# A change to a kernel

A Trainium2 kernel in raw Bass. Each change is traced through the code before it is run; then its result is given, and at the end why.

## The inputs

From the reference program:

~~~python
kernel_name = 'mk_early_fusion_embed_d2_tok_img256_r4_55a93a'
~~~

The reference program's inputs, by name, type and shape:

~~~text
x: float32 [16, 3, 96, 96]
x_txt: int32 [16, 512]
L0_tok_W: float32 [64, 768]
L0_tok_b: float32 [64]
L0_txt_W: float32 [50257, 64]
L0_attn_norm_g: float32 [64]
L0_attn_norm_b: float32 [64]
L0_attn_wq: float32 [64, 64]
L0_attn_bq: float32 [64]
L0_attn_wk: float32 [64, 64]
L0_attn_bk: float32 [64]
L0_attn_wv: float32 [64, 64]
L0_attn_bv: float32 [64]
L0_attn_w1: float32 [64, 128]
L0_attn_b1: float32 [128]
L0_attn_w2: float32 [128, 64]
L0_attn_b2: float32 [64]
L0_attn_fnorm_g: float32 [64]
L0_attn_fnorm_b: float32 [64]
L0_ffn_gate_w: float32 [64, 8]
L0_ffn_gate_b: float32 [8]
L0_ffn_w1: float32 [8, 64, 256]
L0_ffn_b1: float32 [8, 256]
L0_ffn_w2: float32 [8, 256, 64]
L0_ffn_b2: float32 [8, 64]
L1_attn_W_qkv: float32 [192, 64]
L1_attn_b_qkv: float32 [192]
L1_attn_kln_w: float32 [16, 1, 4]
L1_attn_kln_b: float32 [16, 1, 4]
L1_attn_vln_w: float32 [16, 1, 4]
L1_attn_vln_b: float32 [16, 1, 4]
L1_attn_W_proj: float32 [64, 64]
L1_attn_b_proj: float32 [64]
L1_ffn_Wr: float32 [64, 8]
L1_ffn_br: float32 [8]
L1_ffn_ln_g: float32 [8, 64]
L1_ffn_ln_b: float32 [8, 64]
L1_ffn_W1: float32 [8, 64, 256]
L1_ffn_b1: float32 [8, 256]
L1_ffn_W2: float32 [8, 256, 64]
L1_ffn_b2: float32 [8, 64]
~~~

## The kernel

This version passes the check below. Parts that the changes do not touch are left out, as marked.

~~~python
from contextlib import ExitStack
import concourse.bass as bass
from concourse import mybir
F32 = mybir.dt.float32
F32R = mybir.dt.float32r
BF16 = mybir.dt.bfloat16
I32 = mybir.dt.int32
ALU = mybir.AluOpType
ACT = mybir.ActivationFunctionType
AX = mybir.AxisListType.X
P = 128
NB, N_IMG, N_TXT, D = 16, 36, 512, 64
N = N_IMG + N_TXT
SLOTS = 5
IMG = 4
TXT = N_TXT // P
NPAD = SLOTS * P
KC = 6
E = 8
F_ATTN = 128
F_MOE = 256
J = F_MOE // P
# ... lines 23 to 28 left out
LEFT = 2 * P
RIGHT = N - LEFT
POS = 8
PERIOD = 32
SIDES = (RIGHT, LEFT)
ODD = 3 * P
FIRST = (0, RIGHT)
XT3 = 8
TURNED = SLOTS + 1
GROUPS = ((0, 1, 2), (3, 4, 5), (6, 7, 8), (9, 10), (11,), (12,), (13,), (14,), (15,))
GMAX = 3
GATE_AT, COUNT_AT = 320, 320
PARTS = 3
UNITS = 3
XL, YO = 4, 3
# ... lines 44 to 49 stand in the diff
           mixed=12, weighted=5, norm4=3, kvnorm=3, fold=3, resid2=11, norm5=4, route_a=11, route_b=6)
class Steps:
    def __init__(self, engine, sem, name, b, done=0):
        self.engine, self.sem, self.name = engine, sem, name
# ... lines 54 to 63 left out
def in_order(stages, moved, others=()):
    plan = []
    for when, name in stages:
        for b in range(NB):
            plan.append((when + b * PERIOD + moved.get((name, b), 0), len(plan), name, b))
    for when, name, k in others:
        plan.append((when + moved.get((name, k), 0), -1, name, k))
    return [(name, b) for _, _, name, b in sorted(plan)]
def group_of(b):
    for g, members in enumerate(GROUPS):
        if b in members:
            return g, b == members[-1]
# ... lines 76 to 82 stand in the diff
    def take(self, pe, banks, sem, value):
        before = {self.reader[k] for k in banks if k in self.reader}
        for s, v in before:
            pe.wait_ge(s, v)
        for k in banks:
            self.reader[k] = (sem, value)
def early_fusion_kernel(nc, i, out):
    with ExitStack() as ctx:
        def sb(name, shape, dt=F32):
            return ctx.enter_context(nc.sbuf_tensor(name, shape, dt))
        def pair(name, shape, dt=F32, depth=2):
            return [sb(f"{name}{k}", shape, dt) for k in range(depth)]
        sems = {}
        def sem(name):
            if name not in sems:
                sems[name] = ctx.enter_context(nc.semaphore(name))
            return sems[name]
        psum = ctx.enter_context(nc.psum_tensor("psum", [P, 8 * 512], F32))
        def bank(k, n=1):
            return psum[:, 512 * k:512 * (k + n)]
# ... lines 103 to 105 left out
        H = sb("H", [P, NB, SLOTS, D])
# ... lines 107 to 111 left out
        fw1 = scratch[:, E * F_MOE:2 * E * F_MOE]
# ... lines 113 to 116 left out
        ident = w["ident"]
        tri_b, ones_b, ones_img = (sb(n, [P, P], BF16) for n in ("tri_b", "ones_b", "ones_img"))
        eps_t = sb("eps_t", [P, 2])
        split = {}
        wr_both = sb("wr_both", [P, 2 * E], F32R)
        split["wr"] = (wr_both[:, 0:E], wr_both[:, E:2 * E])
        for name, cols in (("ew1", E * F_MOE), ("fw1", E * F_MOE)):
            split[name] = (sb(name + "_hi", [P, cols], F32R), sb(name + "_lo", [P, cols], F32R))
        bq, bk, bv = sb("bq", [P, 1]), sb("bk", [P, 1]), sb("bv", [P, D])
        fb1 = sb("fb1", [P, E * J])
# ... lines 127 to 144 left out
        qst, kh, kl = (pair(n, [P, 2 * ODD], F32R) for n in ("qst", "kh", "kl"))
# ... lines 146 to 160 left out
        at0 = E * RIGHT
# ... lines 162 to 171 left out
        def both(k):
            return bank(k, 2).rearrange("p (h n) -> p h n", h=2)[:, :, 0:RIGHT]
        def by_slot(k, n):
            return bank(k)[:, 0:SLOTS * n].rearrange("p (s n) -> p s n", s=SLOTS)
        def by_side(a, n):
            return a.rearrange("p (h n) -> p h n", h=2)[:, :, 0:n]
        def at(s):
            return s % 2 * ODD + s // 2 * P
        TURN, BACK, WIDE, SCORE, MIX, LOW = (0,), (1,), (2, 3), (4, 5), (6,), (7,)
# ... lines 181 to 188 left out
                  (146.25, "scores3"), (149.75, "scores4"), (155.5, "attend_b"), (162.25, "attend_c"), (168.25, "o_turn"), (181, "t2"),
                  (189.25, "ffn1"), (195, "ffn2"), (207, "y_turn"), (268.5, "t3"), (273.75, "gate"), (288.75, "count"))
        ACT_ONE = ((50.25, "roots1"), (97, "stack1"), (101.5, "q_high"), (106.5, "k_high"), (130.5, "relu0"), (133.75, "relu1"),
                   (137.5, "relu2"), (143.25, "relu3"), (154.25, "relu4"), (161.75, "o_copy"), (180.75, "stack2"),
# ... lines 193 to 199 stand in the diff
        DVE_MOVED = {}
# ... lines 201 to 213 stand in the diff
        MIDDLE = ["fln_b", "fln_g", "fb1", "wkv", "kv_b", "ak", "av", "diag"]
        LATE = [n for n in w if n not in EARLY + MIDDLE + ["ids", "tok_w", "tok_b", "ident"]]
        EARLY_BY_SP = 12
        EARLY_IN, MIDDLE_IN, LATE_IN = 16 * len(EARLY), 16 * (len(MIDDLE) + 1), 16 * (len(LATE) + 1)
        B_STEPS = [(e, c, t) for c, t in ((0, 3), (3, 2), (5, 4), (9, 2)) for e in range(E)]
        NU = len(B_STEPS)
        NEEDED_UNITS = (2 * E, 3 * E, NU)
        def piece(start, *shape):
            size = 1
            for k in shape:
                size *= k
            v = scratch[:, start:start + size]
            if len(shape) == 2:
                return v.rearrange("p (a c) -> p a c", a=shape[0])
# ... lines 228 to 255 stand in the diff
        lg_pair = sb("lg_pair", [P, SLOTS, 2 * E])
        oh2, ex, qq = sb("oh2_", [P, SLOTS, E]), sb("ex", [P, SLOTS]), sb("qq", [P, SLOTS])
# ... lines 258 to 263 stand in the diff
        def weighted_scale(engine, b):
            st = Steps(engine, sem("weighted"), "weighted", b)
            engine.wait_ge(sem(f"y_in{b % 2}"), 16 * SLOTS * (b // 2 + 1))
            engine.wait_ge(sem("top_w"), 4)
            if b >= 1:
                engine.wait_ge(sem("mixed"), (b - 1) * PER["mixed"] + 2)
            st(engine.tensor_tensor(yg[b % 2][:], yg[b % 2][:], bc(top_w[:, b, :], D), ALU.mult))
        def weighted_limits(engine, b):
            st = Steps(engine, sem("weighted"), "weighted", b, 1)
            y = yg[b % 2]
            st(engine.tensor_scalar(above, y[:], FMAX, 1.0e4, ALU.is_gt, ALU.mult))
            st(engine.tensor_scalar(term, y[:], -FMAX, 1.0e4, ALU.is_lt, ALU.mult))
        def weighted_mask(engine, b):
            st = Steps(engine, sem("weighted"), "weighted", b, 3)
            st(engine.tensor_scalar(good.bitcast(I32), yg[b % 2][:], 0.0, 0.0, ALU.mult, ALU.is_equal))
            st.sync()
            st(engine.tensor_tensor(term, above, term, ALU.subtract))
            st.close()
# ... lines 282 to 306 stand in the diff
            pool.wait_ge(sem("euler"), 1)
            pool.wait_ge(sem("norm2a"), NB * PER["norm2a"])
            pool.wait_ge(sem("norm2b"), NB * PER["norm2b"])
            def gather_y(b, slots):
# ... lines 311 to 314 left out
                for s in slots:
                    rows = P if s < TXT else N_IMG
# ... lines 317 to 331 left out
            def input_added(b):
                pool.wait_ge(sem("norm4"), (b + 1) * PER["norm4"])
                pool.tensor_tensor(H[:, b], H[:, b], x4[b % 2][:, 0:SLOTS, :], ALU.add).then_inc(sem("input_added"), 1)
            def second_share(b):
                pool.wait_ge(sem("route_a"), (b + 1) * PER["route_a"])
                if b >= 1:
# ... lines 338 to 351 stand in the diff
        def pe_second(pe, first_experts):
            NARROW, TURN2, TOKENS = (0,), (1,), (0, 1)
            def t4(b):
                banks.take(pe, TURN2, sem("xs4"), b + 1)
                pe.wait_ge(sem("norm4"), (b + 1) * PER["norm4"])
                turn_pairs(pe, x4[b % 2], 1).then_inc(sem("t4"), 1)
            def kv(b):
                banks.take(pe, TOKENS, sem("kv_b"), b + 1)
                pe.wait_ge(sem("xs4"), b + 1)
                pairs_by(pe, 0, xs4[b % 2], w["wkv"]).then_inc(sem("kv_prod"), 1)
            def gram(b):
                banks.take(pe, NARROW, sem("gram_s"), b + 1)
                pe.wait_ge(sem("kvnorm"), (b + 1) * PER["kvnorm"])
                for s in range(SLOTS):
                    rows = P if s < TXT else N_IMG
                    last = pe.matmul(bank(0)[0:D + 1, 0:D + 1], kvn[0:rows, s, 0, :], kvn[0:rows, s, 1, :], start=(s == 0), stop=(s == IMG))
                last.then_inc(sem("gram"), 1)
            def gains_k(b):
                banks.take(pe, NARROW, sem("p1_s"), b + 1)
                pe.wait_ge(sem("gram_s"), b + 1)
                pe.matmul(bank(0)[0:D + 1, 0:D], gram_s, ak[:], start=True, stop=True).then_inc(sem("p1"), 1)
            def gains_v(b):
                banks.take(pe, NARROW, sem("kv_s"), b + 1)
                pe.wait_ge(sem("p1_s"), b + 1)
                pe.matmul(bank(0)[0:D, 0:D], p1_s, av[:], start=True, stop=True).then_inc(sem("p2"), 1)
            def by_q(b):
                banks.take(pe, NARROW, sem("a_s"), b + 1)
                pe.wait_ge(sem("kv_s"), b + 1)
                pe.matmul(bank(0)[0:D, 0:D + 1], kv_s, w["l1_wq"][:], start=True, stop=True).then_inc(sem("p3"), 1)
            def by_proj(b):
                banks.take(pe, NARROW, sem("fold"), (b + 1) * PER["fold"])
# ... lines 383 to 385 left out
                pe.matmul(bank(0)[:, 2 * D:3 * D], a_s[:, D:D + 1].to_broadcast([D, P]), w["wp"][:], start=True, stop=True).then_inc(sem("p4"), 1)
            def proj(b):
                banks.take(pe, NARROW, sem("pre"), b + 1)
# ... lines 389 to 427 stand in the diff
                down(n)
            def t8(b):
# ... lines 430 to 441 stand in the diff
            def roots4(b):
                act.wait_ge(sem("mixed"), (b + 1) * PER["mixed"])
                if b >= 2:
                    act.wait_ge(sem("norm4"), (b - 2) * PER["norm4"] + 1)
                act.activation(sd2[b % 2][:], mv1[b % 2][:, :, 1], ACT.Sqrt, bias=eps_t[:, 0:1]).then_inc(sem("roots4"), 1)
# ... lines 447 to 449 left out
            def roots5(b):
                act.wait_ge(sem("resid2"), (b + 1) * PER["resid2"])
                if b >= 2:
                    act.wait_ge(sem("norm5"), (b - 1) * PER["norm5"])
                act.activation(sd1[b % 2][:, 0, :], mv2[b % 2][:, :, 1], ACT.Sqrt, bias=eps_t[:, 0:1])
                act.activation(sd1[b % 2][:, 1, :], mv2[b % 2][:, :, 1], ACT.Sqrt, bias=eps_t[:, 1:2], scale=1.0 + EPS).then_inc(sem("roots5"), 1)
            def stack4(b):
                act.wait_ge(sem("t4"), b + 1)
                if b >= 2:
                    act.wait_ge(sem("proj"), b - 1)
                act.activation(xs4[b % 2][:, 0:RIGHT], bank(1)[:, 0:RIGHT], ACT.Identity).then_inc(sem("xs4"), 1)
# ... lines 461 to 465 left out
            def gelu_proj(b):
                act.wait_ge(sem("pre"), b + 1)
                if b >= 1:
                    act.wait_ge(sem("resid2"), (b - 1) * PER["resid2"] + 1)
                act.activation(gel[:], pre[:], ACT.Gelu).then_inc(sem("gelu_proj"), 1)
# ... lines 471 to 492 stand in the diff
            def copy_w8(b):
                act.wait_ge(sem("t8"), b + 1)
                if b >= 2:
                    act.wait_ge(sem("share_out"), 16 * (b - 1))
                act.activation(w8t[b % 2], bank(1)[0:E * SLOTS, 0:P], ACT.Identity).then_inc(sem("w8t"), 1)
            table = dict(first_experts, roots4=roots4, roots_kv=roots_kv, roots5=roots5, stack4=stack4, square=square, gelu_proj=gelu_proj, stack5_even=stack5_even, stack5_odd=stack5_odd, copy_w8=copy_w8, gelu=gelu)
            for name, b in in_order(ACT_TWO, ACT_MOVED, units(MOE, GELU_LAG, "gelu") + expert_units(B_START, B_STEP, NU, ((0, "b_stack"), (1.5, "b_relu")))):
                table[name](b)
        def dve_second(dve, first_experts):
            def second_ready(_):
# ... lines 503 to 508 left out
                dve.tensor_reduce(flat, gap[:].rearrange("p b s e -> p (b s) e"), AX, ALU.add).then_inc(sem("top_w"), 1)
# ... lines 510 to 514 left out
                dve.tensor_tensor(top_w[:, :, IMG:SLOTS], ratio_w[:, :, 0:1], kept[:, :, 0:1], ALU.mult).then_inc(sem("top_w"), 1)
# ... lines 516 to 548 left out
            def kv_b(b):
# ... lines 550 to 552 left out
                dve.tensor_tensor(kvt, bank(0, 2)[:, 0:SLOTS * 2 * D].rearrange("p (s c) -> p s c", s=SLOTS), bs(w["kv_b"][:], SLOTS), ALU.add).then_inc(sem("kv_b"), 1)
            def sum_squares(b):
# ... lines 555 to 557 left out
                dve.tensor_reduce(ssq, groups(ksq), AX, ALU.add).then_inc(sem("ssq"), 1)
# ... lines 559 to 573 left out
            def copy_out(name, product, dst, src):
                def f(b):
                    dve.wait_ge(sem(product), b + 1)
                    dve.tensor_copy(dst, src).then_inc(sem(name), 1)
                return f
            def own_heads(b):
                dve.wait_ge(sem("p2"), b + 1)
                dve.tensor_tensor(kv_s, bank(0)[0:D, 0:D], w["heads"][:], ALU.mult).then_inc(sem("kv_s"), 1)
            def add_input(b):
                dve.wait_ge(sem("p3"), b + 1)
                dve.tensor_tensor(a_s, bank(0)[0:D, 0:D + 1], w["eye"][:], ALU.add).then_inc(sem("a_s"), 1)
            def fold(b):
# ... lines 586 to 589 left out
                if b >= 1:
                    dve.wait_ge(sem("proj"), b)
# ... lines 592 to 596 left out
            def pre_bias(b):
                dve.wait_ge(sem("proj"), b + 1)
                if b >= 1:
                    dve.wait_ge(sem("gelu_proj"), b)
                dve.tensor_tensor(pre[:], by_slot(0, D), bs(fold_b, SLOTS), ALU.add).then_inc(sem("pre"), 1)
# ... lines 602 to 608 left out
            def resid2_stats(b):
                st = Steps(dve, sem("resid2"), "resid2", b, 1)
                shared.take(dve, ("stats",), sem("resid2"), (b + 1) * PER["resid2"])
                if b >= 2:
                    dve.wait_ge(sem("norm5"), (b - 1) * PER["norm5"])
                norm_stats(dve, st, H[:, b], mv2[b % 2])
                st.close()
            def norm5(b):
                st = Steps(dve, sem("norm5"), "norm5", b)
                shared.take(dve, ("rs", "zt"), sem("norm5"), b * PER["norm5"] + 4)
# ... lines 619 to 622 left out
                if b >= 1:
                    dve.wait_ge(sem("t5"), b)
                st(dve.reciprocal(rs[:], sd1[b % 2][:]))
                st(dve.tensor_tensor(zt[:], H[:, b], bc(mv2[b % 2][:, :, 0], D), ALU.subtract))
                st.sync()
                st(dve.tensor_tensor(ratio[b % 2][:], sd1[b % 2][:, 1, :], rs[:, 0, :], ALU.mult))
# ... lines 629 to 638 stand in the diff
                low5(b, 1)
            def first_of_largest(st, dst):
                st(dve.tensor_reduce(qq[:], eq[:], AX, ALU.max))
                st.sync()
                st(dve.tensor_tensor(dst, eq[:], bc(qq[:], E), ALU.is_equal))
                st.sync()
            def route_logits(b):
# ... lines 646 to 649 left out
                if b >= 1:
                    dve.wait_ge(sem("share"), b)
                st(dve.tensor_tensor(lg_pair[:], by_slot(1, 2 * E), bc(ratio[b % 2][:], 2 * E), ALU.mult))
# ... lines 653 to 666 left out
            def route_next(b):
# ... lines 668 to 674 left out
            def route_second(b):
                st = Steps(dve, sem("route_b"), "route_b", b)
                dve.wait_ge(sem("share"), b + 1)
# ... lines 678 to 680 left out
                st(dve.tensor_scalar(qq[:], ex[:], 1.0, None, ALU.add))
                st.sync()
                st(dve.reciprocal(qq[:], qq[:]))
            def route_shares(b):
                st = Steps(dve, sem("route_b"), "route_b", b, 5)
                if b >= 2:
                    dve.wait_ge(sem("t8"), b - 1)
                dve.tensor_tensor(oh2[:], oh2[:], bc(ex[:], E), ALU.mult).then_inc(sem("route_c"), 1)
                dve.wait_ge(sem("route_c"), 2 * b + 1)
                dve.tensor_tensor(oh2[:], oh2[:], oh1[:], ALU.add).then_inc(sem("route_c"), 1)
                dve.wait_ge(sem("route_c"), 2 * b + 2)
                to = w8[b % 2][:].rearrange("p e s -> p s e")
                dve.tensor_tensor(to[:, 0:3, :], oh2[:, 0:SLOTS:2, :], bc(qq[:, 0:SLOTS:2], E), ALU.mult)
# ... lines 694 to 722 stand in the diff
        def unit_rows(u):
            e, c, t = B_STEPS[u]
            return e * CP + c * P, t
        def load_unit(sp, u):
# ... lines 727 to 738 left out
        def _(sp):
# ... lines 740 to 747 left out
            sp.dma_start(fw1, i["fw1"]).then_inc(sem("middle_in"), 16)
# ... lines 749 to 758 left out
            for k in range(XT3):
                sp.wait_ge(sem(f"scattered{k}"), 16 * SLOTS * NB // XT3)
            sp.wait_ge(sem("out_zeroed"), 16 * E)
            sp.wait_ge(sem("resid"), NB * PER["resid"])
# ... lines 763 to 770 left out
        def _(pool):
            pool.dma_start(w["ids"][:], i["ids"]).then_inc(sem("ids_in"), 16)
            pool.wait_ge(sem("ids_in"), 16)
            def gather(b, tiles):
                if b >= 2:
                    pool.wait_ge(sem("norm1a"), (b - 2) * PER["norm1a"] + 1)
                for t in tiles:
                    pool.indirect_dma_start(emb[b % 2][:, t, :], None, i["table"], bass.IndirectOffsetOnAxis(w["ids"][:, b * TXT + t:b * TXT + t + 1], 0)).then_inc(sem(f"gathered{b % 2}"), 16)
# ... lines 779 to 794 left out
            def offset(b):
# ... lines 796 to 798 left out
                pool.tensor_tensor(H[:, b], H[:, b], bs(w["fb"][:], SLOTS), ALU.add).then_inc(sem("offset"), 1)
            def low_w(_):
                pool.wait_ge(sem("high_w"), 1)
                pool.tensor_tensor(split["ew1"][1][:], ew1, split["ew1"][0][:].bitcast(F32), ALU.subtract).then_inc(sem("low_w"), 1)
# ... lines 803 to 806 left out
        banks = Banks()
        shared = Banks()
        def turn_pairs(pe, src, k):
            for i in range(3):
                last = pe.transpose(bank(k)[:, i * P:(i + 1) * P], src[:, 2 * i:2 * i + 2, :].rearrange("p s c -> p (s c)"), ident[:])
            return last
        def pairs_by(pe, k, stack, weight):
            n = weight.shape[1]
            for i in range(3):
                cols, rows = (n, P) if i < 2 else (n // 2, N_IMG)
                last = pe.matmul(bank(k, 2)[0:rows, i * n:i * n + cols], stack[:, i * P:i * P + rows], weight[:, 0:cols], start=True, stop=True)
            return last
        def turn_back(pe, src, k):
            for i in range(3):
                last = pe.transpose(bank(k)[:, i * P:(i + 1) * P], src[:, i * P:(i + 1) * P], ident[:])
            return last
        def slots_by(pe, dst, stack, weight, upto=3, first=0):
            n = weight.shape[1]
            for i in range(first, upto):
                cols, at0 = n if i < 2 else n // 2, (i - first) * n
                last = pe.matmul(dst[:, at0:at0 + cols], stack[:, i * P:(i + 1) * P], weight[:, 0:cols], start=True, stop=True)
            return last
        def sides_by(pe, k, weight, stack):
            for h, z in enumerate(SIDES):
                last = pe.matmul(bank(k + h)[:, 0:z], weight[:, h * P:(h + 1) * P], stack[:, 0:z], start=True, stop=True)
            return last
        def two(pe, dst, parts, rhs, cols=slice(None)):
            pe.matmul(dst, parts[0][:, cols], rhs, start=True, stop=False)
            return pe.matmul(dst, parts[1][:, cols], rhs, start=False, stop=True)
        @block.tensor
        def _(pe):
            pe.wait_ge(sem("zero_set"), 1)
            pe.wait_ge(sem("patches_in"), 48)
            for k in range(KC):
                if k % (KC // PATCH_LOADS) == 0:
                    pe.wait_ge(sem(f"patches_in{k // (KC // PATCH_LOADS)}"), 16)
                for h in range(2):
                    last = pe.matmul(bank(h)[h * D:(h + 1) * D, 0:NB * N_IMG // 2], w["tok_w"][:, k, :], patches[:, k, h * NB * N_IMG // 2:(h + 1) * NB * N_IMG // 2],
                                     start=(k == 0), stop=(k == KC - 1))
                    if k == KC - 1:
                        last.then_inc(sem(f"patch_prod{h}"), 1)
            for h in range(2):
                pe.wait_ge(sem("img_t"), h + 1)
                for b in range(8 * h, 8 * h + 8):
                    last = pe.transpose(bank(2 + h)[0:N_IMG, (b % 8) * D:(b % 8 + 1) * D], img_t[:, b * N_IMG:(b + 1) * N_IMG], ident[0:D, 0:D])
                last.then_inc(sem("img_turn"), 1)
# ... lines 853 to 855 left out
            pe.matmul(bank(7)[:, 64:64 + D], w["norm_b"][:].to_broadcast([D, P]), w["wv"][0:D, 0:D], start=True, stop=True).then_inc(sem("bias_prod"), 1)
# ... lines 857 to 873 left out
            def scores(b, s):
                if s == 0:
                    pe.wait_ge(sem("qk_low"), (b + 1) * PER["qk_low"])
                for h, z in enumerate(SIDES):
                    n = b * 2 * SLOTS + 2 * s + h
                    banks.take(pe, (SCORE[h],), sem("relu"), n + 1)
                    dst, q_side = bank(SCORE[h])[:, 0:z], qst[b % 2][:, h * ODD:h * ODD + z]
                    pe.matmul(dst, kh[b % 2][:, at(s):at(s) + P], q_side, start=True, stop=False)
                    pe.matmul(dst, kl[b % 2][:, at(s):at(s) + P], q_side, start=False, stop=True).then_inc(sem("scores"), 1)
            def attend(b, run):
# ... lines 884 to 886 left out
                for s in run:
                    pe.wait_ge(sem("relu"), b * 2 * SLOTS + 2 * s + 2)
                    for h, z in enumerate(SIDES):
                        last = pe.matmul(bank(6)[h * D:(h + 1) * D, 0:z], vv[b % 2][:, s, :], prob[s][:, FIRST[h]:FIRST[h] + z], start=(s == 0), stop=(s == SLOTS - 1))
# ... lines 891 to 919 left out
            def ffn2(b):
                banks.take(pe, LOW, sem("yt"), b + 1)
                pe.wait_ge(sem("ff"), b + 1)
                for h, z in enumerate(SIDES):
                    last = pe.matmul(bank(7)[h * D:(h + 1) * D, 0:z], w["w2"][:], ff[b % 2][:, h * RIGHT:h * RIGHT + z], start=True, stop=True)
# ... lines 925 to 943 left out
            def count(b):
# ... lines 945 to 950 left out
                o, dst = oh_b[g % 2], bank(7)[:, COUNT_AT:COUNT_AT + (n + 1) * E].rearrange("p (s e) -> p s e", e=E)
                pe.matmul(dst[:, 0:n, :], tri_b[:], o[:, 0:n, :], start=True, stop=False, skip_group_check=True)
                for s in range(n):
                    counted = ones_img if s % SLOTS == 0 else ones_b
                    last = pe.matmul(dst[:, s + 1:n + 1, :], counted[:], bs(o[:, s, :], n - s), start=False, stop=(s == n - 1), skip_group_check=True)
                last.then_inc(sem("count"), 1)
            def moe_bias(_):
                banks.take(pe, MIX, sem("moe_bias"), 1)
                pe.wait_ge(sem("middle_in"), MIDDLE_IN)
                for k in range(E * J):
                    last = pe.matmul(bank(6)[:, k:1 + k], fw1[0:D, k * P:(k + 1) * P], w["fln_b"][:, k // J:k // J + 1], start=True, stop=True)
# ... lines 962 to 966 left out
            def b_turn(u):
# ... lines 968 to 971 left out
                banks.take(pe, (u % 2,), sem("b_low"), u + 1)
                for k in range(t):
                    last = pe.transpose(bank(u % 2)[0:D, k * P:(k + 1) * P], xl[u % XL][:, k, :], ident[:])
# ... lines 975 to 978 left out
                pe.wait_ge(sem("b_low"), u + 1)
# ... lines 980 to 982 left out
            def b_down(u):
# ... lines 984 to 986 left out
                for j in range(J):
                    pe.wait_ge(sem(f"b_relu{j}"), u + 1)
                    for h, (a, z) in enumerate(((0, left(t)), (left(t), n))):
                        last = pe.matmul(bank(4 + u % 2)[h * D:(h + 1) * D, 0:z - a], w["ew2"][:, e * J + j, :], bg[u % 2][:, j, a:z], start=(j == 0), stop=(j == J - 1))
                last.then_inc(sem("b_down"), 1)
            def b_back(u):
# ... lines 993 to 995 left out
                last = pe.transpose(bank(6 + u % 2)[:, 0:P], by[u % 2][:, 0:P], ident[:])
                if t > 2:
                    rows = P if t == 4 else D
                    last = pe.transpose(bank(6 + u % 2)[:, P:P + rows], by[u % 2][0:rows, P:2 * P], ident[0:rows, 0:rows])
# ... lines 1000 to 1002 left out
        def _(act):
# ... lines 1004 to 1012 left out
            for h in range(2):
                side = slice(h * D, (h + 1) * D)
# ... lines 1015 to 1094 left out
                act.activation(split["fw1"][0][:], fw1, ACT.Identity).then_inc(sem("high_w"), 1)
# ... lines 1096 to 1126 left out
        def _(dve):
# ... lines 1128 to 1187 left out
            def moe_gains(_):
                dve.wait_ge(sem("moe_bias_prod"), 1)
                dve.tensor_tensor(fb1[:], bank(6)[:, 0:E * J], w["fb1"][:], ALU.add).then_inc(sem("moe_bias"), 1)
                for e in range(E):
                    cols = fw1[:, e * F_MOE:(e + 1) * F_MOE]
# ... lines 1193 to 1197 left out
                dve.tensor_tensor(split["fw1"][1][:], fw1, split["fw1"][0][:].bitcast(F32), ALU.subtract).then_inc(sem("low_moe"), 1)
# ... lines 1199 to 1320 left out
            def place(b):
# ... lines 1322 to 1329 left out
                to = slot_f[:, GROUPS[g][0]:b + 1, :].rearrange("p b s -> p (b s)")
# ... lines 1331 to 1347 left out
            def b_low(u):
# ... lines 1349 to 1351 left out
                dve.tensor_tensor(bx[u % 2][D:P, 0:n], bank(u % 2)[0:D, 0:n], bx[u % 2][0:D, 0:n].bitcast(F32), ALU.subtract).then_inc(sem("b_low"), 1)
# ... lines 1353 to 1418 left out
        fw1=up(a["L1_ffn_W1"]), fb1=hidden(a["L1_ffn_b1"]), fw2=down(a["L1_ffn_W2"]), fb2=dup(a["L1_ffn_b2"].T),
        fln_g=dup(a["L1_ffn_ln_g"].T), fln_b=a["L1_ffn_ln_b"].T,
        ident=np.eye(P, dtype=np.float32), tri=np.triu(np.ones((P, P), np.float32)),
# ... lines 1422 to 1439 left out
~~~

## The check

Each version is built for the chip and then run in the instruction-level simulator with its race detector on. The run must end, and the outputs must be finite and agree with the reference within bounds. A version can fail by a data race, a semaphore race, a deadlock, NaN or inf, wrong values, a read of memory that it has not written, or a refusal by the build. The simulator fills memory that was never written with NaN and refuses most reads of bytes that still belong to an earlier tile. The race detector takes semaphore waits and drains, with what follows from them, as order. Queue order serves between TensorE's matmuls and transposes, except in the row-tile case below; on another engine it does not order a compute instruction's write after an earlier compute instruction's read, whatever the distance. It also counts as data races, when nothing orders them, two engines on one PSUM bank and 32-partition quadrant, reads included; two matmuls from different row tiles of one tiling mode into one bank and quadrant; and two Pool instructions in which different Q7 cores both read or both write the same 16 partitions, the cores being counted from each operand's start partition. A wait on an engine's compute instruction covers its earlier compute instructions. Most reads of SBUF or PSUM bytes last written under another tensor's name are refused, padding included.

## Change 1, to the kernel above

~~~diff
--- before.py
+++ after.py
@@ -44,6 +44,10 @@
 STORE_LAG = 7
 PATCH_LOADS = 3
 XS5 = 3
+TEXT = TXT * P
+IMAGES = {14: (0, 14), 16: (14, 16)}
+NT = NB + len(IMAGES)
+BATCH = [t for t in range(NT) if t not in IMAGES]
 HC = 4
 FMAX = 3.4028234663852886e38
 PER = dict(norm1a=11, norm1b=4, qk_low=3, vals=1, resid=1, norm2a=11, norm2b=5, norm3a=10, norm3b=3, gate=6, place=7,
@@ -76,7 +80,9 @@
 def expert_units(start, step, count, stages):
     return [(start + (u + lag) * step, name, u) for u in range(count) for lag, name in stages]
 def units(middle, lag, name, step=1):
-    return [(middle + (n + lag) * PERIOD / POS, name, n) for n in range(step - 1, NB * POS, step)]
+    return [(middle + (n + lag) * PERIOD / POS, name, n) for n in range(step - 1, NT * POS, step)]
+def tiles(middle, lag, name):
+    return [(middle + (POS * t + lag) * PERIOD / POS, name, t) for t in range(NT)]
 class Banks:
     def __init__(self):
         self.reader = {}
@@ -193,7 +199,7 @@
                    (187.75, "ffn_relu"), (196.75, "y_copy"), (210, "root2"), (230.25, "root3"), (263, "stack3"))
         DVE_ONE = ((34.75, "norm1a"), (52.75, "norm1b"), (98, "q_low"), (113.5, "k_low"), (116.75, "vals"), (159, "resid"),
                    (198.75, "norm2a"), (212.75, "norm2b"), (219.75, "norm3a"), (229.5, "norm3b"), (272.5, "gate"), (282.75, "place"))
-        MOE, DOWN_LAG, GELU_LAG, WEIGH_LAG, SUM_LAG = 145.5, 1.25, 0.5, 2.5, 2.5
+        MOE, DOWN_LAG, GELU_LAG, WEIGH_LAG, SUM_LAG, BACK_LAG, FINISH_LAG = 145.5, 1.25, 0.5, 2.5, 2.5, 12, 11.3
         POOL_MOVED = {}
         PE_MOVED = {}
         ACT_MOVED = {}
@@ -201,13 +207,13 @@
         POOL_TWO = ((-48.25, "gather_first"), (-21.75, "gather_rest"), (1.75, "scale"), (4.75, "limits"), (8.25, "mask"), (56.75, "input_added"),
                     (121.75, "second_share"))
         PE_TWO = ((50.25, "t4"), (51.5, "kv"), (66.75, "gram"), (71.5, "gains_k"), (74.75, "gains_v"), (77.5, "by_q"), (79.5, "by_proj"),
-                  (86, "proj"), (105.5, "t5"), (111, "route"), (134.25, "t8"), (193.25, "back"))
+                  (86, "proj"), (105.5, "t5"), (111, "route"), (134.25, "t8"))
         ACT_TWO = ((44.5, "roots4"), (52, "stack4"), (56, "square"), (62, "roots_kv"), (92.75, "gelu_proj"), (98.5, "roots5"),
                    (107.5, "stack5_even"), (108.75, "stack5_odd"), (136, "copy_w8"))
         DVE_TWO = ((23.75, "mixed"), (26.75, "mixed_stats"), (48.75, "norm4"), (56.25, "kv_b"), (58.5, "sum_squares"), (60.75, "kvnorm_inv"),
                    (63.75, "kvnorm"), (69, "gram_s"), (71.25, "p1_s"), (79.5, "own_heads"), (80.5, "add_input"), (85.75, "fold"), (89.5, "pre_bias"),
                    (92.5, "resid2"), (93.25, "resid2_stats"), (96.75, "norm5"), (109.5, "low5_even"), (110.5, "low5_odd"), (112.75, "route_logits"), (120.75, "route_first"),
-                   (122, "route_next"), (125.25, "route_second"), (130.75, "route_shares"), (190.75, "finish"))
+                   (122, "route_next"), (125.25, "route_second"), (130.75, "route_shares"))
         B_START, B_STEP, B_READY = -45, 2.7, -60
         block = ctx.enter_context(nc.Block())
         EARLY = [n for n in ("pe", "norm_b", "norm_g", "wq", "wk", "wv", "bq", "bk", "bv", "w1", "b1", "w2", "b2", "fg", "fb", "gw", "gb", "tri", "order", "base", "limit")]
@@ -228,28 +234,32 @@
             if len(shape) == 3:
                 return v.rearrange("p (a k c) -> p a k c", a=shape[0], k=shape[1])
             return v
-        hid = [piece(k * 2 * RIGHT, 2, RIGHT) for k in range(J * UNITS)]
-        at0 = J * UNITS * 2 * RIGHT
+        hid = [piece(k * TEXT, TEXT) for k in range(J * UNITS)]
+        at0 = J * UNITS * TEXT
         kvn = scratch[:, at0:at0 + SLOTS * 2 * (D + 1)].rearrange("p (s e c) -> p s e c", s=SLOTS, e=2)
         at0 += SLOTS * 2 * (D + 1)
-        part = [piece(at0 + k * RIGHT, RIGHT) for k in range(PARTS)]
+        part = [piece(at0 + k * LEFT, LEFT) for k in range(PARTS)]
         spare = prob_t[:].rearrange("p s n -> p (s n)")
         ssq, ksd, krs = (spare[:, k * SLOTS * 32:(k + 1) * SLOTS * 32].rearrange("p (s g) -> p s g", s=SLOTS) for k in range(3))
         above, term = (spare[:, 512 + k * SLOTS * D:512 + (k + 1) * SLOTS * D].rearrange("p (s c) -> p s c", s=SLOTS) for k in range(2))
         x5 = spare[:, 1280:1280 + SLOTS * D].rearrange("p (s c) -> p s c", s=SLOTS)
-        total = [spare[:, 1600 + k * ODD:1600 + (k + 1) * ODD] for k in range(2)]
+        total = [spare[:, 1600 + k * LEFT:1600 + (k + 1) * LEFT] for k in range(2)]
         wide_x = X[:].rearrange("p b s c -> p (b s c)")
-        share = [wide_x[:, k * E * RIGHT:(k + 1) * E * RIGHT].rearrange("p (e n) -> p e n", e=E) for k in range(2)]
+        share = [wide_x[:, k * E * LEFT:(k + 1) * E * LEFT].rearrange("p (e n) -> p e n", e=E) for k in range(2)]
         x4 = xt
         w8t = [ff[1][0:E * SLOTS, (1 + k) * P:(2 + k) * P] for k in range(2)]
         free_t = xt3_t[:].rearrange("p k s c -> p (k s c)")
         kvt, ksq = [free_t[:, k * SLOTS * 2 * D:(k + 1) * SLOTS * 2 * D].rearrange("p (s c) -> p s c", s=SLOTS) for k in range(2)]
+        of_half, used = 7 * N_IMG, 2 * SLOTS * 2 * D
+        few = wide_x[:, 2 * E * LEFT:2 * E * LEFT + E * N_IMG].rearrange("p (e n) -> p e n", e=E)
+        img_share = {14: (free_t[:, used:used + (E - 1) * of_half].rearrange("p (e n) -> p e n", e=E - 1), spare[:, 1600 + 2 * LEFT:1600 + 2 * LEFT + of_half].unsqueeze(1)), 16: (few[:, 0:E - 1], few[:, E - 1:E])}
         yg = uu
         gram_s, p1_s, kv_s, a_s, fold_b = ff[0][0:D + 1, 0:D + 1], ff[0][0:D + 1, 128:128 + D], ff[0][0:D, 256:256 + D], ff[0][0:D, 384:384 + D + 1], ff[1][:, 0:D]
         fold_w = emb[0][:, 0:2, :].rearrange("p t c -> p (t c)")
         pre, gel = vv[0], vv[1]
         good = rr[0][:, 0:SLOTS, :]
         xs5 = (kh[0], kh[1], kl[0])
+        xs_img = kl[1]
         xs4 = ot
         ratio = pair("ratio", [P, SLOTS])
         w8 = pair("w8_", [P, E, SLOTS])
@@ -258,6 +268,23 @@
         euler = sb("euler", [P, SLOTS])
         def unit(n):
             return divmod(n, POS)
+        def width(t):
+            return (IMAGES[t][1] - IMAGES[t][0]) // 2 * N_IMG if t in IMAGES else LEFT
+        def last_batch(t):
+            return IMAGES[t][1] - 1 if t in IMAGES else BATCH.index(t)
+        def tile_x(t):
+            if t in IMAGES:
+                return xs_img[:, IMAGES[t][0] * N_IMG:IMAGES[t][1] * N_IMG]
+            return xs5[BATCH.index(t) % XS5][:, 0:TEXT]
+        def tile_share(t, e):
+            if t in IMAGES:
+                return img_share[t][e // (E - 1)][:, e % (E - 1)]
+            return share[BATCH.index(t) % 2][:, e]
+        def image_at(b):
+            t = next(t for t, (a, z) in IMAGES.items() if a <= b < z)
+            a, z = IMAGES[t]
+            side, k = divmod(b - a, (z - a) // 2)
+            return t, side, k * N_IMG
         def groups(a):
             return a.rearrange("p s (g c) -> p s g c", c=HC)
         BY_DVE = 3
@@ -282,25 +309,37 @@
         def spread(sp, b):
             sp.wait_ge(sem("w8t"), b + 1)
             if b >= 2:
-                sp.wait_ge(sem(f"share_in{b % 2}"), 32 * (b // 2))
+                sp.wait_ge(sem(f"share_in{b % 2}"), 64 * (b // 2))
             buf = share_buf[b % 2]
             sp.dma_start(buf.rearrange("e (s p) -> (e s) p", p=P), w8t[b % 2]).then_inc(sem("share_out"), 16)
             if b == 1:
                 stored(sp, NU)
                 sp.wait_ge(sem("b_back"), NU)
             if b >= 2:
-                sp.wait_ge(sem("weigh"), POS * (b - 1))
+                sp.wait_ge(sem("weigh"), POS * (BATCH[b - 2] + 1))
             sp.wait_ge(sem("share_out"), 16 * (b + 1))
-            for h, z in enumerate(SIDES):
-                sp.dma_start(share[b % 2][h * D:(h + 1) * D, :, 0:z], buf[:, h * ODD:h * ODD + z].unsqueeze(0).to_broadcast([D, E, z])).then_inc(sem(f"share_in{b % 2}"), 16)
+            for h in range(2):
+                sp.dma_start(share[b % 2][h * D:(h + 1) * D, :, :], buf[:, h * ODD:h * ODD + LEFT].unsqueeze(0).to_broadcast([D, E, LEFT])).then_inc(sem(f"share_in{b % 2}"), 16)
+            t, side, at0 = image_at(b)
+            for dst, src in zip(img_share[t], (buf[0:E - 1], buf[E - 1:E])):
+                sp.dma_start(dst[side * D:(side + 1) * D, :, at0:at0 + N_IMG], src[:, LEFT:RIGHT].unsqueeze(0).to_broadcast([D, src.shape[0], N_IMG])).then_inc(sem(f"share_in{b % 2}"), 16)
         def outputs(sp):
             spread(sp, 0)
-            for b in range(NB):
-                if b + 1 < NB:
+            for t in range(NT):
+                if t in IMAGES:
+                    if t > 14:
+                        sp.wait_ge(sem("finish"), t + 1)
+                    else:
+                        spread(sp, last_batch(t) + 2)
+                        sp.wait_ge(sem("finish"), t + 1)
+                    for b in range(*IMAGES[t]):
+                        sp.dma_start(out[b, 0:N_IMG, :], H[0:N_IMG, b, IMG, :]).then_inc(sem("out_stored"), 16)
+                    continue
+                b = BATCH.index(t)
+                if b + 1 < NB - 1:
                     spread(sp, b + 1)
-                sp.wait_ge(sem("finish"), b + 1)
+                sp.wait_ge(sem("finish"), t + 1)
                 sp.dma_start(out[b, N_IMG:N, :].rearrange("(t p) c -> p t c", p=P), H[:, b, 0:TXT, :]).then_inc(sem("out_stored"), 16)
-                sp.dma_start(out[b, 0:N_IMG, :], H[0:N_IMG, b, IMG, :]).then_inc(sem("out_stored"), 16)
             sp.wait_ge(sem("out_stored"), 32 * NB)
         def pool_second(pool):
             pool.memset(euler[:], 2.718281828459045).then_inc(sem("euler"), 1)
@@ -338,14 +377,15 @@
                     pool.wait_ge(sem("route_b"), b * PER["route_b"])
                 pool.tensor_tensor(ex[:], euler[:], mx[:], ALU.pow).then_inc(sem("share"), 1)
             def summed(n):
-                b, e = unit(n)
+                t, e = unit(n)
                 if e == 0:
                     return
                 pool.wait_ge(sem("weigh"), n + 1)
-                m = b * (POS - 1) + e
+                m = t * (POS - 1) + e
                 if e >= 2:
                     pool.wait_ge(sem("summed"), m - 1)
-                pool.tensor_tensor(total[b % 2][:, 0:RIGHT], total[b % 2][:, 0:RIGHT], part[m % PARTS], ALU.add).then_inc(sem("summed"), 1)
+                z = width(t)
+                pool.tensor_tensor(total[t % 2][:, 0:z], total[t % 2][:, 0:z], part[m % PARTS][:, 0:z], ALU.add).then_inc(sem("summed"), 1)
             table = dict(gather_first=gather_first, gather_rest=gather_rest, scale=scale, limits=limits, mask=mask, input_added=input_added, second_share=second_share, summed=summed)
             for name, b in in_order(POOL_TWO, POOL_MOVED, units(MOE, SUM_LAG, "summed")):
                 table[name](b)
@@ -389,39 +429,40 @@
                 pe.wait_ge(sem("fold"), (b + 1) * PER["fold"])
                 pairs_by(pe, 0, xs4[b % 2], fold_w).then_inc(sem("proj"), 1)
             def t5(b):
-                banks.take(pe, TURN2, sem("xs5"), 2 * (b + 1))
+                banks.take(pe, TURN2, sem("xs5"), 3 * (b + 1))
                 pe.wait_ge(sem("norm5"), (b + 1) * PER["norm5"])
                 for k in range(2):
                     pe.transpose(bank(1)[:, k * P:(k + 1) * P], x5[:, 2 * k:2 * k + 2, :].rearrange("p s c -> p (s c)"), ident[:])
                 pe.transpose(bank(1)[0:D, LEFT:RIGHT], x5[0:N_IMG, IMG, :], ident[0:N_IMG, 0:N_IMG]).then_inc(sem("t5"), 1)
             def route(b):
                 banks.take(pe, TURN2, sem("route_a"), b * PER["route_a"] + 1)
-                pe.wait_ge(sem("xs5"), 2 * (b + 1))
-                for s in range(SLOTS):
-                    at0 = s % 2 * ODD + s // 2 * P
-                    last = pe.matmul(bank(1)[:, s * 2 * E:(s + 1) * 2 * E], xs5[b % XS5][:, at0:at0 + P], wr_both[:], start=True, stop=True)
+                pe.wait_ge(sem("xs5"), 3 * (b + 1))
+                for s in range(TXT):
+                    at0 = s % 2 * LEFT + s // 2 * P
+                    pe.matmul(bank(1)[:, s * 2 * E:(s + 1) * 2 * E], xs5[b % XS5][:, at0:at0 + P], wr_both[:], start=True, stop=True)
+                last = pe.matmul(bank(1)[0:N_IMG, IMG * 2 * E:SLOTS * 2 * E], xs_img[:, b * N_IMG:(b + 1) * N_IMG], wr_both[:], start=True, stop=True)
                 last.then_inc(sem("route_prod"), 1)
             def up_half(n, j):
-                b, e = unit(n)
+                t, e = unit(n)
                 if n == 0 and j == 0:
                     pe.wait_ge(sem("low_moe"), 1)
                 if n % POS == 0 and j == 0:
-                    pe.wait_ge(sem("xs5"), 2 * (b + 1))
-                banks.take(pe, (2 + 2 * j, 3 + 2 * j), sem("gelu"), J * n + j + 1)
+                    pe.wait_ge(sem("xs5"), 3 * (last_batch(t) + 1))
+                m = J * n + j
+                banks.take(pe, (2 + m % 4,), sem("gelu"), m + 1)
                 k = (e * J + j) * P
-                for h, z in enumerate(SIDES):
-                    last = two(pe, bank(2 + 2 * j + h)[:, 0:z], split["fw1"], xs5[b % XS5][:, h * ODD:h * ODD + z], slice(k, k + P))
-                last.then_inc(sem("up"), 1)
+                two(pe, bank(2 + m % 4)[:, 0:2 * width(t)], split["fw1"], tile_x(t), slice(k, k + P)).then_inc(sem("up"), 1)
             def up(n):
                 up_half(n, 0)
                 up_half(n, 1)
             def down(n):
-                b, e = unit(n)
+                t, e = unit(n)
+                z = width(t)
                 banks.take(pe, (6 + n % 2,), sem("weigh"), n + 1)
                 for j in range(J):
                     pe.wait_ge(sem("gelu"), J * n + j + 1)
-                    for h, z in enumerate(SIDES):
-                        last = pe.matmul(bank(6 + n % 2)[h * D:(h + 1) * D, 0:z], w["fw2"][:, e * J + j, :], hid[(J * n + j) % (J * UNITS)][:, h, 0:z], start=(j == 0), stop=(j == J - 1))
+                    for h in range(2):
+                        last = pe.matmul(bank(6 + n % 2)[h * D:(h + 1) * D, 0:z], w["fw2"][:, e * J + j, :], hid[(J * n + j) % (J * UNITS)][:, h * z:(h + 1) * z], start=(j == 0), stop=(j == J - 1))
                 last.then_inc(sem("down"), 1)
             def down_two(n):
                 down(n - 1)
@@ -430,12 +471,16 @@
                 banks.take(pe, TURN2, sem("w8t"), b + 1)
                 pe.wait_ge(sem("route_b"), (b + 1) * PER["route_b"])
                 pe.transpose(bank(1)[0:E * SLOTS, 0:P], w8[b % 2][:].rearrange("p e s -> p (e s)"), ident[:]).then_inc(sem("t8"), 1)
-            def back(b):
-                banks.take(pe, TURN2, sem("finish"), b + 1)
-                pe.wait_ge(sem("summed"), (b + 1) * (POS - 1))
-                turn_back(pe, total[b % 2], 1).then_inc(sem("back"), 1)
+            def back(t):
+                banks.take(pe, TOKENS if width(t) < LEFT else TURN2, sem("finish"), t + 1)
+                pe.wait_ge(sem("summed"), (t + 1) * (POS - 1))
+                n = N_IMG if t in IMAGES else P
+                dst = bank(0, 2) if t in IMAGES else bank(1)
+                for k in range(width(t) // n):
+                    last = pe.transpose(dst[0:n, k * P:(k + 1) * P], total[t % 2][:, k * n:(k + 1) * n], ident[:])
+                last.then_inc(sem("back"), 1)
             table = dict(first_experts, t5=t5, gram=gram, gains_k=gains_k, t4=t4, gains_v=gains_v, route=route, by_q=by_q, kv=kv, by_proj=by_proj, proj=proj, t8=t8, back=back, up=up, down=down_two)
-            for name, b in in_order(PE_TWO, PE_MOVED, units(MOE, 0, "up") + units(MOE, DOWN_LAG, "down", 2)
+            for name, b in in_order(PE_TWO, PE_MOVED, units(MOE, 0, "up") + units(MOE, DOWN_LAG, "down", 2) + tiles(MOE, BACK_LAG, "back")
                                     + expert_units(B_START, B_STEP, NU, ((0, "b_turn"), (1.1, "b_up"), (2.6, "b_down"), (4.15, "b_back")))):
                 table[name](b)
         def act_second(act, first_experts):
@@ -471,22 +516,25 @@
             def stack5(b, h):
                 act.wait_ge(sem("t5"), b + 1)
                 if b >= XS5:
-                    act.wait_ge(sem("up"), J * POS * (b - XS5 + 1))
+                    act.wait_ge(sem("up"), J * POS * (BATCH[b - XS5] + 1))
                     act.wait_ge(sem("route_prod"), b - XS5 + 1)
-                side, cols = slice(h * D, (h + 1) * D), slice(h * ODD, h * ODD + SIDES[h])
-                act.activation(xs5[b % XS5][side, cols], bank(1)[side, 0:SIDES[h]], ACT.Identity).then_inc(sem("high5"), 1)
+                side, cols = slice(h * D, (h + 1) * D), slice(h * LEFT, (h + 1) * LEFT)
+                act.activation(xs5[b % XS5][side, cols], bank(1)[side, 0:LEFT], ACT.Identity).then_inc(sem("high5"), 1)
+                if h == 0:
+                    act.activation(xs_img[0:D, b * N_IMG:(b + 1) * N_IMG], bank(1)[0:D, LEFT:RIGHT], ACT.Identity).then_inc(sem("high5"), 1)
             def stack5_even(b):
                 stack5(b, 0)
             def stack5_odd(b):
                 stack5(b, 1)
             def gelu_half(n, j):
-                b, e = unit(n)
-                act.wait_ge(sem("up"), J * n + j + 1)
+                t, e = unit(n)
+                m, z = J * n + j, 2 * width(t)
+                act.wait_ge(sem("up"), m + 1)
                 if n < UNITS and j == 0:
                     act.wait_ge(sem("b_down"), NU)
                 if n >= UNITS:
                     act.wait_ge(sem("down"), n - UNITS + 1)
-                act.activation(hid[(J * n + j) % (J * UNITS)], both(2 + 2 * j), ACT.Gelu, bias=fb1[:, e * J + j:e * J + j + 1]).then_inc(sem("gelu"), 1)
+                act.activation(hid[m % (J * UNITS)][:, 0:z], bank(2 + m % 4)[:, 0:z], ACT.Gelu, bias=fb1[:, e * J + j:e * J + j + 1]).then_inc(sem("gelu"), 1)
             def gelu(n):
                 gelu_half(n, 0)
                 gelu_half(n, 1)
@@ -629,10 +677,13 @@
                 st(dve.tensor_tensor(x5, zt[:], bc(rs[:, 1, :], D), ALU.mult))
                 st.close()
             def low5(b, h):
-                dve.wait_ge(sem("high5"), 2 * b + h + 1)
-                side, other, cols = slice(h * D, (h + 1) * D), slice((1 - h) * D, (2 - h) * D), slice(h * ODD, h * ODD + SIDES[h])
-                high = xs5[b % XS5][side, cols].bitcast(F32)
-                dve.tensor_tensor(xs5[b % XS5][other, cols], bank(1)[side, 0:SIDES[h]], high, ALU.subtract).then_inc(sem("xs5"), 1)
+                side, other, cols = slice(h * D, (h + 1) * D), slice((1 - h) * D, (2 - h) * D), slice(h * LEFT, (h + 1) * LEFT)
+                dve.wait_ge(sem("high5"), 3 * b + 1 + 2 * h)
+                dve.tensor_tensor(xs5[b % XS5][other, cols], bank(1)[side, 0:LEFT], xs5[b % XS5][side, cols].bitcast(F32), ALU.subtract).then_inc(sem("xs5"), 1)
+                if h == 0:
+                    img = slice(b * N_IMG, (b + 1) * N_IMG)
+                    dve.wait_ge(sem("high5"), 3 * b + 2)
+                    dve.tensor_tensor(xs_img[D:P, img], bank(1)[0:D, LEFT:RIGHT], xs_img[0:D, img].bitcast(F32), ALU.subtract).then_inc(sem("xs5"), 1)
             def low5_even(b):
                 low5(b, 0)
             def low5_odd(b):
@@ -694,29 +745,42 @@
                 st(dve.tensor_tensor(to[:, 3:SLOTS, :], oh2[:, 1:SLOTS:2, :], bc(qq[:, 1:SLOTS:2], E), ALU.mult))
                 st.close()
             def weigh(n):
-                b, e = unit(n)
+                t, e = unit(n)
+                z = width(t)
                 dve.wait_ge(sem("down"), n + 1)
                 if e == 0:
-                    dve.wait_ge(sem(f"share_in{b % 2}"), 32 * (b // 2 + 1))
-                    if b >= 2:
-                        dve.wait_ge(sem("back"), b - 1)
-                    dst = total[b % 2][:, 0:RIGHT]
+                    if t in IMAGES:
+                        for k in range(2):
+                            dve.wait_ge(sem(f"share_in{k}"), 64 * ((last_batch(t) + 1) // 2))
+                    else:
+                        b = BATCH.index(t)
+                        dve.wait_ge(sem(f"share_in{b % 2}"), 64 * (b // 2 + 1))
+                    if t >= 2:
+                        dve.wait_ge(sem("back"), t - 1)
+                    dst = total[t % 2]
                 else:
-                    m = b * (POS - 1) + e
+                    m = t * (POS - 1) + e
                     if m > PARTS:
                         dve.wait_ge(sem("summed"), m - PARTS)
                     dst = part[m % PARTS]
-                dve.scalar_tensor_tensor(out=dst, in0=bank(6 + n % 2)[:, 0:RIGHT], scalar=w["fb2"][:, e:e + 1], in1=share[b % 2][:, e, :], op0=ALU.add, op1=ALU.mult).then_inc(sem("weigh"), 1)
-            def finish(b):
-                dve.wait_ge(sem("back"), b + 1)
-                dve.wait_ge(sem("norm5"), (b + 1) * PER["norm5"])
-                dve.tensor_tensor(H[:, b], H[:, b], by_slot(1, D), ALU.add).then_inc(sem("finish"), 1)
+                dve.scalar_tensor_tensor(out=dst[:, 0:z], in0=bank(6 + n % 2)[:, 0:z], scalar=w["fb2"][:, e:e + 1], in1=tile_share(t, e)[:, 0:z], op0=ALU.add, op1=ALU.mult).then_inc(sem("weigh"), 1)
+            def finish(t):
+                dve.wait_ge(sem("back"), t + 1)
+                dve.wait_ge(sem("norm5"), (last_batch(t) + 1) * PER["norm5"])
+                if t in IMAGES:
+                    a, z = IMAGES[t]
+                    k = (z - a) // 2
+                    to = H[0:N_IMG, a:z, IMG, :].rearrange("p (h k) c -> p k h c", h=2)
+                    dve.tensor_tensor(to, to, bank(0, 2)[0:N_IMG, 0:k * P].rearrange("p (k h c) -> p k h c", k=k, h=2), ALU.add).then_inc(sem("finish"), 1)
+                else:
+                    b = BATCH.index(t)
+                    dve.tensor_tensor(H[:, b, 0:TXT, :], H[:, b, 0:TXT, :], bank(1)[:, 0:LEFT].rearrange("p (s n) -> p s n", s=TXT), ALU.add).then_inc(sem("finish"), 1)
             table = dict(first_experts, second_ready=second_ready, mixed=mixed, mixed_stats=mixed_stats, norm4=norm4, kv_b=kv_b, sum_squares=sum_squares, kvnorm_inv=kvnorm_inv, kvnorm=kvnorm, own_heads=own_heads,
                          add_input=add_input, fold=fold, pre_bias=pre_bias, resid2=resid2, resid2_stats=resid2_stats, norm5=norm5, low5_even=low5_even, low5_odd=low5_odd,
                          route_logits=route_logits, route_first=route_first, route_next=route_next, route_second=route_second, route_shares=route_shares, finish=finish, weigh=weigh,
                          gram_s=copy_out("gram_s", "gram", gram_s, bank(0)[0:D + 1, 0:D + 1]),
                          p1_s=copy_out("p1_s", "p1", p1_s, bank(0)[0:D + 1, 0:D]))
-            for name, b in in_order(DVE_TWO, DVE_MOVED, units(MOE, WEIGH_LAG, "weigh") + expert_units(B_START, B_STEP, NU, ((0, "b_low"), (3.1, "b_bias"), (4.4, "b_copy"))) + [(B_READY, "second_ready", 0)]):
+            for name, b in in_order(DVE_TWO, DVE_MOVED, units(MOE, WEIGH_LAG, "weigh") + tiles(MOE, FINISH_LAG, "finish") + expert_units(B_START, B_STEP, NU, ((0, "b_low"), (3.1, "b_bias"), (4.4, "b_copy"))) + [(B_READY, "second_ready", 0)]):
                 table[name](b)
         def left(t):
             return LEFT if t > 2 else P
~~~

### Trace

1. Hunks in the diff's order.
   - Constants: `TEXT=512`, `IMAGES={14:(0,14),16:(14,16)}`, `NT=18`, `BATCH=[0..13,15,17]`.
   - `units` runs over `NT*POS`; new `tiles` helper; new `BACK_LAG` and `FINISH_LAG`. `back` and `finish` leave the per-batch tables.
   - Scratch: `hid` pieces of 512, `part` and `total` of 256, `share` of 8x256, new `few`, `img_share`, and `xs_img=kl[1]`.
   - Helpers `width`, `last_batch`, `tile_x`, `tile_share`, `image_at`.
   - SP: `spread` issues four DMAs per batch on `share_in{b%2}`; `outputs` walks tiles.
   - Pool: `summed` by tile width.
   - PE: `t5` and `route` with `xs5` at 3 per batch, one bank per up half (2 to 5), `down`, `back` over banks 0 and 1.
   - ACT: `stack5` gets a third activation; `gelu_half` reads one bank.
   - DVE: `low5` gets a third subtraction; `weigh` and `finish` by tile.

2. Sizes. `hid` shrinks, and `part` goes from 292 to 256 columns. `total` and the image share end at 1600+512+252=2364 in `spare`, where the old `total` reached 1600+768=2368. `few` ends at 4096+288=4384, under the old 4672 of `wide_x`. `free_t` must hold 1280+7*252=3044; the shape of `xt3_t` is in omitted lines. Eight blocks of `TURNED`=6 slots of 64 give 3072, but this is not shown. `xs_img` needs 576 of the 768 columns of `kl[1]`.

3. Who last used `kl[1]`? `scores(15)` on PE reads it. ACT writes `xs_img` after `t5`, a later PE instruction, so the wait covers the read. This closes.

4. Matmul legality. `up_half` writes 512, 504 or 72 columns, each at most one 2 KiB bank. `down` writes each side at most 256 wide at partitions 0 and 64. Column ranges 0:z and z:2z match the side order: for tile 14, batches 0 to 6 lie in side 0 and 7 to 13 in side 1, as `image_at` gives. Values agree.

5. Up banks. m=0,1,2,3 use banks 2,3,4,5; m=4 returns to bank 2, and `banks.take` waits for gelu 1. ACT waits `up` at m+1. `hid[m%6]` is reused by unit n after `down` n-2, which covers unit n-3. At n=143, m=286 and 287 use banks 4 and 5. Closed.

6. `spread` counts. Each batch adds 64 to `share_in{b%2}`. b=14 waits 64*7=448 before adding more, so no partial count is mistaken. Tile 14's `weigh` waits 448 on both semaphores, meaning even batches 0..12 and odd 1..13. Tile 16 waits 512 on both. `spread(15)` is issued at t=14 and waits `weigh` 8*(BATCH[13]+1)=112, tiles 0 to 13; these do not depend on it. `out_stored` gets 16 text and 16 image stores, 512 = 32*16.

7. Could `back` and `finish` deadlock? `finish(t)` stands at unit lag 11.3 on DVE, after `weigh(8t+7)` (9.5) and `weigh(8t+8)` (10.5). `back(t)` stands at 12 on PE. The last `down` before it is the pair 8t+8, 8t+9 at 10.25, and it needs `weigh(8t+7)` at most, which DVE reaches before `finish(t)`. No cycle. `stack5(15)` waits for the ups of tile 12, scheduled by about 561, and stands near 588. Closed.

8. `route`. The image matmul now writes only `bank(1)[0:36, 64:80]`, while `route_logits` reads `by_slot(1, 2*E)` on 128 partitions. Are rows 36 to 127 unwritten? `t5` wrote `bank(1)[:, 0:256]` on all partitions, and `start=True` clears bits, not data (the Trainium skill, PSUM page). These are finite values, and the resulting weights land at `buf` columns 292 to 383, which no share DMA reads. Closed for values.

9. `finish` of an image tile: `to` is `[36,k,2,64]`, and PSUM column k*128+h*64+c comes from partition h*64+c of `total`. The shapes agree. Seven transposes of 128 columns fill banks 0 and 1 without crossing a bank edge. `banks.take(TOKENS...)` covers both banks' recorded readers.

10. `stack5` and `low5` counts. ACT per batch: even half gives `high5` 3b+1, image gives 3b+2, odd half gives 3b+3. DVE waits `3*b+1+2*h`, so 3b+1 and 3b+3, and 3b+2 for the image. `xs5` rises by 3, matching `3 * (b + 1)`. The counts hold and each SBUF operand is written before it is read.

11. Is each PSUM quadrant held by one engine at a time over those instructions? With b=0, ACT issues `act.activation(xs5..., bank(1)[side, 0:LEFT])`, partitions 0:64, raising `high5` to 1. Next, with no wait between, it issues `act.activation(xs_img[0:D...], bank(1)[0:D, LEFT:RIGHT])`, also partitions 0:64, raising it to 2. DVE executes `dve.wait_ge(sem("high5"), 3*b+1+2*h)`, that is 1, and then `dve.tensor_tensor(xs5[...][other, cols], bank(1)[side, 0:LEFT], ...)`, partitions 0:64 of bank 1.

12. The DVE read is therefore ordered only after ACT's first read. ACT's image read neither precedes the DVE wait nor waits for DVE. Both touch bank 1, quadrants 0 and 1. Disjoint columns 0:256 and 256:292 do not help: the PSUM page of the Trainium skill says that reads against reads collide on bank and quadrant, whatever the columns. Before the change, ACT's next instruction after `high5` 2b+1 read partitions 64:128 while DVE read 0:64, other quadrants. The wait at 3b+2 comes only after the DVE text read, so it does not order this pair.

13. The other pairs: the DVE image read (0:64) beside ACT's odd read (64:128) uses different quadrants. The DVE odd read waits for 3b+3, after all ACT reads. Only the pair of step 11 is open, and it recurs for every b from 0 to 15.

14. Weighing. Counts, tile order, widths and store totals hold in the printed lines; the size of `xt3_t` is unseen. The unordered ACT and DVE reads of bank 1, partitions 0:64, are present on every schedule from the first batch of the second layer, since nothing in either queue orders them. The forecast is a PSUM bank conflict reported as a data race, met before any output comparison.

Verdict before the run: it fails with a data race (chance of passing: 5 in 100).

### Result

The version failed with a data race.

~~~text
PsumBankConflict: PSUM bank conflict (core 0): DVE READ(psum) and the earlier Activation READ(psum) both use PSUM bank 1, partitions 0-31, and nothing orders them: the earlier instruction is Activation instruction #482 and engine DVE is only synchronized with Activation instructions through #481.
Prior Instruction I-8318 : ACT Activation out=[dt.float32r@kl1_set:[[768, 64], [1, 36]]] in=[dt.float32@psum_set+768:[[4096, 64], [1, 36]], 0, 1, 0] func=ActivationFunctionType.Identity  update:S[high5]++1
Current Instruction I-11913 : DVE TensorTensor wait:S[high5]>=1 out=[dt.float32r@kh0_set+49152:[[768, 64], [1, 256]]] in=[dt.float32@psum_set+512:[[4096, 64], [1, 256]], dt.float32@kh0_set:[[768, 64], [1, 256]]] op=AluOpType.subtract  update:S[xs5]++1
~~~

## Trying a fix

Steps 11 and 12 found this. ACT #482 is the image copy that raises `high5` to 2; DVE's wait for 1 covers only #481. A repair must make `low5`'s first text subtraction wait for 3b+2; the odd half keeps 3b+3.

~~~diff
--- before.py
+++ after.py
@@ -679,9 +679,8 @@
             def low5(b, h):
                 side, other, cols = slice(h * D, (h + 1) * D), slice((1 - h) * D, (2 - h) * D), slice(h * LEFT, (h + 1) * LEFT)
-                dve.wait_ge(sem("high5"), 3 * b + 1 + 2 * h)
+                dve.wait_ge(sem("high5"), 3 * b + 2 + h)
                 dve.tensor_tensor(xs5[b % XS5][other, cols], bank(1)[side, 0:LEFT], xs5[b % XS5][side, cols].bitcast(F32), ALU.subtract).then_inc(sem("xs5"), 1)
                 if h == 0:
                     img = slice(b * N_IMG, (b + 1) * N_IMG)
-                    dve.wait_ge(sem("high5"), 3 * b + 2)
                     dve.tensor_tensor(xs_img[D:P, img], bank(1)[0:D, LEFT:RIGHT], xs_img[0:D, img].bitcast(F32), ALU.subtract).then_inc(sem("xs5"), 1)
             def low5_even(b):
~~~

With 3b+2 for h=0, both ACT reads of partitions 0 to 63 precede both DVE reads there. ACT's odd read may still run beside them, but in other quadrants. The removed wait is implied, and no count or ACT wait changes, so no cycle arises. The remaining risk is a second fault hidden by the first: the image tiles' banks and shares. A pass is likelier than not. Chance of passing: 77 in 100.

The patched version passed the check.

The pass confirms that `3 * b + 2 + h`, with the later wait removed, closes the reported pair and that the check meets no second fault; the patched version was not run on a chip. The patch cures the fault. The even text subtraction gives up only its overlap with ACT's image read, the overlap that was the fault. The words "A repair must" above are too strict: making ACT's image read wait for the even text subtraction would order the pair too.

## Why change 1 failed

The rule is in the PSUM page of the Trainium skill: two engines on one PSUM bank and 32-partition quadrant need an order, read against read and disjoint columns included. The old kernel was protected because ACT's next PSUM read, the odd half, used partitions 64:128, other quadrants. The change put the image read in between and left DVE's first wait at one increment.

On a chip, overlapping ScalarE and VectorE reads of one bank and quadrant raise `PSUM_COLLISION` and can return wrong data, per the PSUM page. The two reads can run together here, so a chip could be harmed (not run).

The trace in hindsight. The forecast was right, and by the real cause; steps 11 and 12 decided it. One side remark of step 12 is false: in the old kernel ACT's next instruction after `high5` 2b+1 was not the odd half for b from 0 to 13, because `roots4(b+2)` stands at 108.5+32b, between `stack5_even(b)` at 107.5+32b and `stack5_odd(b)` at 108.75+32b. It reads SBUF only, so the odd half was still the next PSUM read and the forecast is unaffected. The pass of the patched version, which leaves all the rest unchanged, agrees with the closures of steps 6, 7 and 8 on `share_in` counts, deadlock and the unwritten route rows.

To carry over. When an engine gains a further PSUM access, check that waits order it, before or after, against each access of another engine to the same bank and 32-partition quadrants, reads against reads and disjoint columns included.
